# A change to a kernel

A Trainium2 kernel in Tile. Each change is traced through the code before it is run; then its result is given, and at the end why.

## The inputs

From the reference program:

~~~python
kernel_name = 'mk_conv_attn_hybrid_d2_conv_nhwc128_65abf6'
~~~

The reference program's inputs, by name, type and shape:

~~~text
x: float32 [16, 56, 56, 128]
L0_conv_w_qkv: float32 [128, 384]
L0_conv_pos_emb: float32 [13, 13]
L0_conv_w_out: float32 [128, 128]
L0_conv_b_out: float32 [128]
L1_attn_W: float32 [384, 128]
L1_attn_b: float32 [384]
L1_ffn_W: float32 [128, 128]
L1_ffn_V: float32 [128, 128]
L1_ffn_gamma: float32 [128]
L1_ffn_beta: float32 [128]
~~~

## The kernel

This version passes the check below. Parts that the changes do not touch are left out, as marked.

~~~python
import heapq
import random
from contextlib import ExitStack
import concourse.bass as bass
import concourse.tile as tile
from concourse import mybir
from concourse.masks import make_identity, make_upper_triangular
from concourse._compat import with_exitstack
F32 = mybir.dt.float32
AF = mybir.ActivationFunctionType
ALU = mybir.AluOpType
AX = mybir.AxisListType
WS = 7
DISP = 3
NEG = -1e30
HEADS, HD = 4, 32
U_ORDER = (7, 0, 1, 2, 3, 4, 5, 6)
KB = 7
WARM = 12
TOL2 = 2.0 ** -38
KEYS = ('f', 'a', 'k')
class Buf:
    def __init__(self, tag):
        self.tag = tag
        self.place = None
class Step:
    def __init__(self, engine, cost, rank, emit, after, takes, drops, lag):
        self.engine, self.cost, self.rank, self.emit = engine, cost, rank, emit
        self.takes, self.drops, self.lag = takes, drops, lag
        self.tiles = False
        self.then = []
        self.missing = 0
        for a in after:
            if a is not None:
                a.then.append(self)
                self.missing += 1
class Plan:
    HOP = 0.06
    MARGIN = 0.12
    PASSES = 200
    AHEAD = (30.0, 20.0, 10.0, 5.0)
    SWITCH = 0.1
    NEAR = 3.0
    def __init__(self, bufs):
        self.bufs = dict(bufs)
        self.steps = []
    def step(self, engine, cost, rank, emit, after=(), takes=(), drops=(), lag=None):
        if isinstance(cost, tuple):
            cost, lag = cost
        lag = cost if lag is None else lag
        if engine not in ("PE", "SP"):
            lag += self.MARGIN
        s = Step(engine, cost, rank, emit, after, takes, drops, lag)
        s.n = len(self.steps)
        self.steps.append(s)
        return s
    def run(self, missing, then, rank, gate, begin=None, done=None):
        events, ready, busy, tiles = [], {}, {}, {}
        start = [None] * len(self.steps)
        n = 0
        def push(t, kind, s):
            nonlocal n
            n += 1
            heapq.heappush(events, (t, n, kind, s))
# ... lines 65 to 125 left out
        def begin(s):
            takes = [d for d in s.takes if d not in where]
            tags = [d.tag for d in takes]
            if any(len(left[tag]) < tags.count(tag) for tag in tags):
                return False
            for d in takes:
                where[d], before = left[d.tag].pop(0)
                if before is not None:
                    behind.setdefault(s.n, []).extend(users[before])
            return True
        def done(s):
            for d in s.drops:
                count[d] -= 1
                if not count[d]:
                    left[d.tag].append((where[d], d))
# ... lines 141 to 148 left out
        if any(t is None for t in start):
# ... lines 150 to 164 left out
    def emit(self):
# ... lines 166 to 181 left out
        start, self.span, where, _ = best
        for d, place in where.items():
            d.place = place
        for s in sorted(self.steps, key=lambda s: start[s.n]):
            s.emit()
# ... lines 187 to 206 left out
):
    nc = tc.nc
    B, H, W, C = x.shape
    P = 128
    T = H * W
    NCH = P // 4
    CH = T // NCH
    CK = P
    G = 4
    GT = G * CK
    GROUPS = [(t0, [CK] * G) for t0 in range(0, T - GT + 1, GT)]
    GROUPS.append((T // GT * GT, [T % GT]))
    assert T % GT == CK // 2
    NG = len(GROUPS)
    assert (H + DISP) ** 2 + GT <= 8 * 512 and H % NG == 0 and T % NCH == 0 and CH % KB == 0
    SIDE = H + DISP
    NW = W // WS
    WT = WS * WS
    UT = NW * WT
    NU = H // WS
    const = ctx.enter_context(tc.tile_pool(name="const", bufs=1))
    dram = ctx.enter_context(
        tc.tile_pool(name="dram", bufs=1, space=bass.MemoryType.DRAM)
    )
    NJ = CH // KB
    NQ = B // 4
    NS = 8
    x3_d = dram.tile([B * T, C], F32, name="x3_d")
    xs_d = dram.tile([NJ, P, B - 1, KB, NCH], F32, name="xs_d")
    xn_d = {
        key: dram.tile([B - 1, NG - 1, 4, P, P], F32, name=f"xn{key}_d") for key in KEYS
    }
    hold = ctx.enter_context(tc.tile_pool(name="hold", bufs=1))
    xt_bufs = [hold.tile([P, G * NG, C], F32, name=f"xt_buf{i}") for i in range(3)]
    xw_bufs = [hold.tile([P, NU, 512], F32, name=f"xw_buf{i}") for i in range(2)]
    oT_buf0 = hold.tile([P, NU, 512], F32, name="oT_buf0")
    spare = [hold.tile([P, G * NG, C], F32, name=f"spare{i}") for i in range(2)]
    staged = hold.tile([P, CH, NCH], F32, name="staged")
    def group_tokens(g):
        return GROUPS[g][0], GROUPS[g][0] + sum(GROUPS[g][1])
    def chunks_of(g, xt):
        return xt[: GROUPS[g][1][0], G * g : G * g + len(GROUPS[g][1]), :]
    def whole_chunks(g, xt):
        return xt[:, G * g : G * g + len(GROUPS[g][1]), :]
    def tokens_of(g, image):
        t0, t1 = group_tokens(g)
        return image[t0:t1].rearrange("(k p) c -> p k c", p=GROUPS[g][1][0])
    def load_group(b, xt, g, engine):
        engine.dma_start(
            chunks_of(g, xt), tokens_of(g, x[b].rearrange("h w c -> (h w) c"))
        )
    TB = T // 32
    def block_part(to, q):
        return flat(to)[32 * q : 32 * (q + 1), 0:T].rearrange("p (t c) -> p t c", c=32)
    def load_blocks(b, to, q):
        nc.sync.dma_start(
            block_part(to, q),
            x[b]
            .rearrange("h w c -> (h w) c")
            .rearrange("(t p) c -> p t c", p=32)[:, :, 32 * q : 32 * (q + 1)],
        )
    def load_xs(to, m, first, last):
        nc.sync.dma_start(
            to.rearrange("p n c -> p (n c)").rearrange("p (b f) -> p b f", b=B)[
                :, first:last
            ],
            xs_d[m, :, first:last].rearrange("p b k n -> p b (k n)"),
        )
    def last_xs(to, m):
        part = to.rearrange("p n c -> p (n c)").rearrange(
            "p (b k n) -> p b k n", b=B, k=KB
        )[:, B - 1]
        nc.gpsimd.tensor_copy(part, staged[:, KB * m : KB * (m + 1), :])
    def flat(to):
        dims = " ".join("abc"[: len(to.shape) - 1])
        return to.rearrange(f"p {dims} -> p ({dims})")
    def load_x3(to, m, first, last):
        src = x3_d.rearrange("(g q j) c -> q g (j c)", q=P, j=CH)
        nc.sync.dma_start(
            flat(to)[:, 0 : NQ * KB * C].rearrange("p (g f) -> p g f", g=NQ)[
                :, first:last
            ],
            src[:, first:last, KB * C * m : KB * C * (m + 1)],
        )
    s0 = ExitStack()
    front = s0.enter_context(tc.tile_pool(name="front", bufs=1))
    ident = const.tile([P, P], F32, name="ident")
    make_identity(nc, ident)
    mhalf = const.tile([P, 1], F32, name="mhalf")
    nc.gpsimd.memset(mhalf, -0.5)
    mean_sb = front.tile([P, P], F32, name="mean_sb")
    nc.gpsimd.memset(mean_sb, 1.0 / C)
    pb_sb = front.tile([P, WT], F32, name="pb_sb")
# ... lines 300 to 302 left out
    def constant(name, shape, src, queue=nc.sync, pool=front):
        to = pool.tile(shape, F32, name=name)
        queue.dma_start(to, src)
        return to
    gavg_sb = constant("gavg_sb", [P, P], group_avg)
    wqkv_sb = constant("wqkv_sb", [P, 3 * P], w_qkv)
    wmask_sb = constant("wmask_sb", [P, 2, NW, WT], win_mask)
    nc.sync.dma_start(pb_sb[0:WT, :], pos_bias)
    nc.sync.dma_start(pb_sb[64 : 64 + WT, :], pos_bias)
    wout_sb = constant("wout_sb", [P, P], w_out)
    bout_sb = constant("bout_sb", [P, C], b_out.partition_broadcast(P))
    raw = front.tile([P, GT], F32, name="raw")
# ... lines 315 to 319 left out
    causal_sb = front.tile([P, P], F32, name="causal_sb")
# ... lines 321 to 324 left out
    bqk_neg = front.tile([P, 2], F32, name="bqk_neg")
    bqk_one = front.tile([P, 2], F32, name="bqk_one")
    awc_sb = front.tile([P, 3 * P], F32, name="awc_sb")
    fwTc_sb = front.tile([P, P], F32, name="fwTc_sb")
    bst = const.tile([P, B * NS, 6], F32, name="bst")
    def stir(to, n):
        for _ in range(n):
            nc.tensor.matmul(to, ident, ident, start=True, stop=True)
    with ExitStack() as s1:
        keep = s1.enter_context(tc.tile_pool(name="keep", bufs=1))
        work = s1.enter_context(tc.tile_pool(name="work", bufs=2))
        small = s1.enter_context(tc.tile_pool(name="small", bufs=4))
        def bank(buf, p, *dims):
            n = 1
            for m in dims:
                n *= m
            v = banks[buf.place][:p, 0:n]
            return v.rearrange("p (a b) -> p a b", a=dims[0]) if len(dims) > 1 else v
        owned = {}
        def own(buf, *shape):
            key = buf.tag, buf.place
            if key == ("A", 0):
                return raw.rearrange("p (k c) -> p k c", k=G)
            if key not in owned:
                owned[key] = keep.tile(list(shape), F32, name=f"{buf.tag}_{buf.place}")
            return owned[key]
        AT_SPARE = {"xm": 0, "xp": 3}
        def at_spare(buf):
            k = AT_SPARE[buf.tag] + buf.place
            if k >= NG:
                return flat(xw_bufs[k - NG])[:, NU * 512 - GT :]
            return flat(spare[1])[:, GT * k : GT * (k + 1)]
        NQ2 = 64 + WT
        psum = bass.MemoryType.PSUM
        ps = s1.enter_context(tc.tile_pool(name="ps", bufs=1, space=psum))
        BK = 512
        pairs = [ps.tile([P, 2, BK], F32, name=f"pair{i}") for i in range(2)]
        banks = [ps.tile([P, BK], F32, name=f"bank{i}") for i in range(3)]
        state_bank = ps.tile([P, C + 1], F32, name="state_bank")
        for pair in pairs:
            nc.vector.memset(pair, 0.0)
        p_bufs = []
        for i in range(2):
            pb = keep.tile([P, 2, NW, 64], F32, name=f"p_buf{i}")
            nc.gpsimd.memset(pb[..., WT:], 0.0)
            p_bufs.append(pb)
        x_bufs = []
        for i in range(2):
            if i:
                xb = flat(oT_buf0)[:, NU * 512 - 64 * NW :]
                xb = xb.rearrange("p (w k) -> p w k", w=NW)
            else:
                xb = keep.tile([P, NW, 64], F32, name=f"x_buf{i}")
            nc.gpsimd.memset(xb[..., WT:], 0.0)
            x_bufs.append(xb)
        q_bufs = []
        for i in range(2):
            qb = keep.tile([P, UT], F32, name=f"q_buf{i}")
            q_bufs.append(qb)
        v_bufs = []
        for i in range(2):
            vb = keep.tile([P, G, C + 1], F32, name=f"v_buf{i}")
# ... lines 387 to 391 left out
        plan = Plan(
            {
# ... lines 394 to 404 left out
                "s": 2,
                "pT": 1,
                "xn": 1,
                "xnT": 1,
# ... lines 409 to 417 left out
        SLOT = 13.0
        LEAD = 2.6
        made = {}
        def with_bias():
            wm = wmask_sb.rearrange("p a w k -> p (a w) k")
            nc.vector.tensor_tensor(
                wm, wm, pb_sb.unsqueeze(1).to_broadcast([P, 2 * NW, WT]), ALU.add
            )
        def biases_qk():
            nc.vector.tensor_scalar(bqk_neg, bqk_sb, -1.0, None, ALU.mult)
            nc.vector.tensor_scalar(bqk_one, bqk_sb, 1.0, None, ALU.add)
        def centre(w, to, n, after):
            o, bc = {}, Buf("b")
            def means():
                o["pc"] = bank(bc, P, n)
                nc.tensor.matmul(o["pc"], mean_sb, w, start=True, stop=True)
            def less():
                nc.vector.tensor_tensor(to, w, o["pc"], ALU.subtract)
                nc.vector.tensor_scalar(to, to, float(C) ** 0.5, None, ALU.mult)
            s = plan.step("PE", 0.7, -1.0, means, [after], takes=[bc])
            return plan.step("DVE", 1.2, -1.0, less, [s], drops=[bc, weights])
        weights = Buf("A")
        s = issued = plan.step("SP", 0.1, -1.0, lambda: None, takes=[weights], lag=19.0)
        made["mask"] = plan.step("DVE", 1.6, -1.0, with_bias, [s])
        made["bqk"] = plan.step("DVE", 0.3, 0.5, biases_qk, [s])
        made["awc"] = centre(awT_sb, awc_sb, 3 * P, s)
        made["fwTc"] = centre(fwT_sb, fwTc_sb, P, s)
        def load(b, rank, paced):
            t = {"xt": xt_bufs[b % 3]}
            bufs = [Buf(f"xt{NG * (b % 3) + g}") for g in range(NG)]
            if b == 0:
                first = plan.step("SP", 0.1, rank, lambda: None, takes=bufs)
                parts = []
                for g in range(NG):
                    parts.append(
                        plan.step(
                            "SP", 0.1, rank, lambda: None, [first], lag=4.8 + 0.8 * g
                        )
                    )
                loads[b] = parts
                return t, bufs, parts
            parts = []
            for g in range(NG):
                after = [issued] if b < 3 else [loads[b - 3][g]]
                if b == 2:
                    def touch(g=g):
                        nc.gpsimd.memset(t["xt"][0:1, G * g, 0:1], 0.0)
# ... lines 465 to 469 left out
                def emit(g=g):
                    load_group(b, t["xt"], g, nc.sync)
                parts.append(
                    plan.step(
                        "SP",
# ... lines 475 to 477 left out
                        after,
                        takes=[bufs[g]],
                        lag=6.0 if b < 3 else 5.0,
                    )
                )
            loads[b] = parts
            return t, bufs, parts
        loads = {}
        def load_turned(b, rank):
            buf = Buf("spare")
            parts = []
            for q in range(4):
                parts.append(
                    plan.step(
                        "SP",
                        2.4,
                        rank + q,
                        lambda q=q: load_blocks(b, spare[0], q),
                        [issued, *parts[-1:]],
                        takes=[buf],
                        lag=12.0 if b < 3 else 7.0,
                    )
                )
            return buf, parts
        def transpose_group(pt, xg):
            for cc in range(xg.shape[1]):
                nc.tensor.transpose(
                    pt[:, CK * cc : CK * (cc + 1)], xg[:, cc, :], ident
                )
        def part(g, full, mini):
            return full if g < NG - 1 else mini
        def held_by(steps, t0, t1):
            return steps[t0 // GT : (t1 - 1) // GT + 1]
        def image_rows(xw_buf):
            return flat(xw_bufs[xw_buf.place])[:, 0 : SIDE * SIDE].rearrange(
                "p (y c) -> p y c", y=SIDE
            )
        def turned(b, t, loaded, xw_buf, rank):
# ... lines 516 to 519 left out
            R = H // NG
# ... lines 521 to 524 left out
                def turn_rows(j=j):
                    n = R * W
                    nc.vector.transpose(
                        image_rows(xw_buf)[:, R * j : R * (j + 1), 0:W],
                        flat(spare[0])[:, n * j : n * (j + 1)],
                    )
# ... lines 531 to 542 left out
            for g in range(0 if b else NG):
                bt = Buf("b")
                rk = rank + SLOT * 6.0 * g / NG
                def turn(g=g, bt=bt):
                    t0, t1 = group_tokens(g)
                    xg = whole_chunks(g, t["xt"])
                    pt = bank(bt, P, CK * xg.shape[1])
                    o[g] = pt[:, 0 : t1 - t0]
                    transpose_group(pt, xg)
                def copy(g=g):
                    xw = image_rows(xw_buf)
                    t0, t1 = group_tokens(g)
                    at = t0
                    while at < t1:
                        y, c = divmod(at, W)
                        m = 0 if c else (t1 - at) // W
                        n = m * W if m else min(W - c, t1 - at)
                        src = o[g][:, at - t0 : at - t0 + n]
                        if m:
                            src = src.rearrange("p (y c) -> p y c", y=m)
                            nc.scalar.copy(xw[:, y : y + m, 0:W], src)
                        else:
                            nc.scalar.copy(xw[:, y, c : c + n], src)
                        at += n
                pe = plan.step(
                    "PE",
                    part(g, (0.44, 0.60), (0.11, 0.28)),
                    rk,
                    turn,
                    [loaded[g]],
                    takes=[bt, xw_buf],
                )
                cp = plan.step(
                    "ACT",
                    part(g, (0.58, 0.71), (0.15, 0.28)),
                    rk,
                    copy,
                    [pe],
                    drops=[bt],
# ... lines 582 to 584 left out
            for j in range(NG):
                def stat(j=j):
                    if o["st"] is None:
                        o["st"] = small.tile(
                            [P, NG, 6], F32, tag="gst", name=f"gst_{b}", bufs=2
                        )
                    rows = image_rows(xw_buf)[:, R * j : R * (j + 1), 0:W]
                    nc.vector.bn_stats(o["st"][:, j, :], rows)
# ... lines 593 to 604 left out
            def again():
                xw = image_rows(xw_buf)
                nc.gpsimd.tensor_copy(xw[:, 0:H, W:SIDE], xw[:, 0:H, 0:DISP])
                nc.gpsimd.tensor_copy(xw[:, H:SIDE, :], xw[:, 0:DISP, :])
            def mean():
                o["mv"] = small.tile([P, 2], F32, tag="mv", name=f"mv_{b}", bufs=2)
                nc.vector.bn_aggr(o["mv"], o["st"].rearrange("p g s -> p (g s)"))
            def group_mean():
                if b == 0:
                    stir(state_bank[:, 0:P], 6)
                o["pg"] = bank(bg, P, 1)
                nc.tensor.matmul(o["pg"], gavg_sb, o["mv"][:, 0:1], start=True, stop=True)
            def spread():
                o["gm"] = small.tile([P, 1], F32, tag="gm", name=f"gm_{b}", bufs=2)
                nc.vector.tensor_scalar(o["gm"], o["pg"], -1.0, None, ALU.mult)
                d = small.tile([P, 1], F32, tag="gd", name=f"gd_{b}", bufs=2)
                nc.vector.tensor_scalar(d, o["pg"], o["mv"][:, 0:1], None, ALU.subtract)
                o["q"] = small.tile([P, 1], F32, tag="gq", name=f"gq_{b}", bufs=2)
                nc.vector.tensor_scalar(
                    o["q"], d, d, o["mv"][:, 1:2], ALU.mult, ALU.add
                )
            def group_var():
                if b == 0:
                    stir(state_bank[:, 0:P], 3)
                o["pv"] = bank(bv, P, 1)
                nc.tensor.matmul(o["pv"], gavg_sb, o["q"], start=True, stop=True)
            def eps():
                o["ve"] = small.tile([P, 1], F32, tag="gve", name=f"gve_{b}", bufs=2)
                nc.vector.tensor_scalar(o["ve"], o["pv"], 1e-5, None, ALU.add)
            def root():
                o["rs"] = small.tile([P, 1], F32, tag="grs", name=f"grs_{b}", bufs=2)
                nc.gpsimd.tensor_tensor(o["rs"], o["ve"], mhalf, ALU.pow)
            def shift():
                if b == 0:
                    stir(state_bank[:, 0:P], 6)
                o["nb"] = small.tile([P, 1], F32, tag="gnb", name=f"gnb_{b}", bufs=2)
                nc.gpsimd.tensor_tensor(o["nb"], o["gm"], o["rs"], ALU.mult)
            s = plan.step("DVE", (0.26, 0.35), rk, mean, stats)
            s = plan.step("PE", (0.15, 0.29), rk, group_mean, [s], takes=[bg])
            s = plan.step("DVE", (0.49, 0.57), rk, spread, [s], drops=[bg])
            s = plan.step("PE", (0.16, 0.32), rk, group_var, [s], takes=[bv])
            s = plan.step("DVE", (0.06, 0.15), rk, eps, [s], drops=[bv])
            s = plan.step("POOL", (0.52, 0.55), rk, root, [s])
# ... lines 648 to 650 left out
        def row_parts(u):
            y0 = WS * u + DISP
            if y0 + WS <= H:
                return ((0, y0, WS),)
            return ((0, y0, H - y0), (H - y0, 0, WS - (H - y0)))
        last_turn = [None, None]
        last_score = [None, None]
        last_value = [None, None]
        def window_row(b, u, i, o, t, taken, normed, xw_buf, oT_buf, rank):
            n = f"{b}_{u}"
            d = {}
            bq, bk, bv = Buf("b"), Buf("b"), Buf("b")
            kT, v, s, pT = Buf("kT"), Buf("v"), Buf("s"), Buf("pT")
            asc, apt, apa = Buf("a"), Buf("a"), Buf("a")
            qT = q_bufs[i % 2]
            pr = p_bufs[i % 2]
            nb = 2 * NW
            def gather_windows():
                y = DISP + WS * u
                d["xk"] = x_bufs[i % 2]
                nc.scalar.activation(
                    d["xk"][:, :, 0:WT].rearrange("p w (i j) -> p w i j", i=WS),
                    image_rows(xw_buf)[:, y : y + WS, DISP:SIDE].rearrange(
                        "p i (w j) -> p w i j", w=NW
                    ),
                    AF.Identity,
                    bias=o["nb"],
                    scale=o["rs"],
                )
            def proj(j, key, buf):
                xk = d["xk"][:, :, 0:WT]
                d[key] = bank(buf, P, NW, WT)
                nc.tensor.matmul(
                    d[key], wqkv_sb[:, j * P : (j + 1) * P], xk, start=True, stop=True
                )
            def q_out():
                nc.scalar.activation(
                    qT,
                    d["pq"].rearrange("p w k -> p (w k)"),
                    AF.Copy,
                    scale=HD**-0.5,
                )
            def k_out():
                d["kT"] = own(kT, P, UT)
                nc.scalar.copy(d["kT"], d["pk"].rearrange("p w k -> p (w k)"))
            def values():
                d["pv"] = bank(bv, P, NW // 2, P)
                for w2 in range(NW // 2):
                    nc.tensor.matmul(
                        d["pv"][:, w2, :],
                        d["xk"][:, 2 * w2 : 2 * w2 + 2, :].rearrange(
                            "p w k -> p (w k)"
                        ),
                        wqkv_sb[:, 2 * P : 3 * P],
                        start=True,
                        stop=True,
                    )
            def v_out():
                d["v"] = own(v, P, NW // 2, P)
                nc.scalar.copy(d["v"], d["pv"])
            def scores():
                sc = pairs[asc.place]
                d["sc"] = sc
                for w in range(NW):
                    for hh in range(2):
                        for hp in range(2):
                            r = HD * (2 * hp + hh)
                            nc.tensor.matmul(
                                sc[64 * hh : 64 * hh + WT, hp, w * WT : (w + 1) * WT],
                                qT[r : r + HD, w * WT : (w + 1) * WT],
                                d["kT"][r : r + HD, w * WT : (w + 1) * WT],
                                start=True,
                                stop=True,
                            )
            def masked():
                d["s"] = own(s, P, 2, NW, WT)
                mask = wmask_sb[:, 1 if u == NU - 1 else 0]
                nc.vector.tensor_tensor(
                    d["s"].rearrange("p h w k -> p h (w k)"),
                    d["sc"][:, :, 0:UT],
                    mask.rearrange("p w k -> p (w k)")
                    .unsqueeze(1)
                    .to_broadcast([P, 2, UT]),
                    ALU.add,
                )
                d["sf"] = d["s"].rearrange("p h w k -> p (h w) k")
            def maxima():
                d["mx"] = small.tile([P, nb], F32, tag="mx", name=f"mx_{n}")
                nc.vector.tensor_reduce(d["mx"], d["sf"], AX.X, ALU.max)
            def minus():
                nc.gpsimd.tensor_tensor(
                    d["sf"],
                    d["sf"],
                    d["mx"].unsqueeze(2).to_broadcast([P, nb, WT]),
                    ALU.subtract,
                )
            prf = pr.rearrange("p h w k -> p (h w) k")[:, :, 0:WT]
            def expo():
                nc.scalar.activation(prf, d["sf"], AF.Exp)
            def sums():
                d["sm"] = small.tile([P, nb], F32, tag="sm", name=f"sm_{n}")
                nc.vector.tensor_reduce(d["sm"], prf, AX.X, ALU.add)
                d["rc"] = small.tile([P, nb], F32, tag="rc", name=f"rc_{n}")
                nc.vector.reciprocal(d["rc"], d["sm"])
            def scaled():
                nc.gpsimd.tensor_tensor(
                    prf, prf, d["rc"].unsqueeze(2).to_broadcast([P, nb, WT]), ALU.mult
                )
            def turn():
                pt = pairs[apt.place].rearrange("p h (w q) -> p h w q", w=NW // 2)
                d["pt"] = pt
                for hp in range(2):
                    for w2 in range(NW // 2):
                        nc.tensor.transpose(
                            pt[:, hp, w2, 0:NQ2],
                            pr[0:NQ2, hp, 2 * w2 : 2 * w2 + 2, :].rearrange(
                                "p w k -> p (w k)"
                            ),
                            ident[0:NQ2, 0:NQ2],
                        )
            def turn_out():
                d["pT"] = own(pT, P, 2, NW // 2, P)
                nc.scalar.copy(d["pT"][..., 0:NQ2], d["pt"][..., 0:NQ2])
            def mix():
                pa = pairs[apa.place]
                d["pa"] = pa
                for w2 in range(NW // 2):
                    for h in range(HEADS):
                        for par in range(2):
                            a = 64 * par
                            nc.tensor.matmul(
                                pa[HD * h : HD * (h + 1), par, w2 * WT : (w2 + 1) * WT],
                                d["v"][a : a + WT, w2, HD * h : HD * (h + 1)],
                                d["pT"][
                                    a : a + WT, h // 2, w2, 64 * (h % 2) : 64 * (h % 2) + WT
                                ],
                                start=True,
                                stop=True,
                            )
            def mix_out():
                if "oT" not in t:
                    t["oT"] = flat(oT_buf0)
                rows = t["oT"][:, DISP : DISP + T].rearrange(
                    "p (y w q j) -> p q w y j", y=H, w=NW // 2, q=2
                )
                first = t["oT"][:, 0:T].rearrange("p (y c) -> p y c", y=H)
                last = NW // 2 - 1
                for par in range(2):
                    src = d["pa"][:, par, 0 : UT // 2].rearrange(
                        "p (w i j) -> p w i j", w=NW // 2, i=WS
                    )
                    for i0, y0, m in row_parts(u):
                        at, ys = slice(i0, i0 + m), slice(y0, y0 + m)
                        pieces = [(rows[:, 0, :, ys], src[:, :, at])]
# ... lines 805 to 811 left out
                        for to, piece in pieces:
                            nc.scalar.copy(to, piece)
            st = plan.step
            xk = st("ACT", (0.48, 0.59), rank, gather_windows, [*taken, *normed, last_value[i % 2]], drops=[xw_buf])
            pq = st("PE", (0.67, 0.83), rank, lambda: proj(0, "pq", bq), [xk, last_score[i % 2]], takes=[bq])
            q = st("ACT", (0.48, 0.59), rank, q_out, [pq], drops=[bq])
            pk = st("PE", (0.67, 0.83), rank, lambda: proj(1, "pk", bk), [pq], takes=[bk])
            k = st("ACT", (0.48, 0.59), rank, k_out, [pk], takes=[kT], drops=[bk])
            pv = st("PE", (0.89, 1.06), rank, values, [pk], takes=[bv])
            last_value[i % 2] = pv
            vo = st("ACT", (0.48, 0.59), rank, v_out, [pv], takes=[v], drops=[bv])
            sc = st("PE", (0.88, 0.95), rank, scores, [q, k, last_turn[i % 2]], takes=[asc], drops=[kT])
            last_score[i % 2] = sc
            m = st("DVE", (0.88, 0.97), rank, masked, [sc, None if b else made["mask"]], takes=[s], drops=[asc])
            m = st("DVE", (0.87, 0.96), rank, maxima, [m])
            m = st("POOL", (1.47, 1.51), rank, minus, [m])
            e = st("ACT", (0.77, 0.88), rank, expo, [m], drops=[s])
            m = st("DVE", (1.17, 1.26), rank, sums, [e])
            m = st("POOL", (1.48, 1.52), rank, scaled, [m])
            tu = st("PE", (0.77, 0.94), rank, turn, [m], takes=[apt])
            last_turn[i % 2] = tu
            tu = st("ACT", (0.81, 0.92), rank, turn_out, [tu], takes=[pT], drops=[apt])
            mi = st("PE", (0.74, 0.81), rank, mix, [tu, vo], takes=[apa], drops=[pT, v])
            sc.tiles = mi.tiles = True
            cost = (0.91, 1.04) if u < NU - 1 else (1.47, 1.65)
            return st("ACT", cost, rank, mix_out, [mi], takes=[oT_buf], drops=[apa])
        last_pd = [[], []]
        chain = {"state": None, "kept": None, "buf": None, "project": None, "a": None, "f": None, "k": None}
        def blocks_moved(key, b, g):
            return key in KEYS and b < B - 1 and g < NG - 1
        def through_dram(key, b, g, src, xp, rank, after, drops):
            there = xn_d[key][b, g]
            runs = there.rearrange("s (q i) r -> i (s q) r", q=4)
            def away():
                nc.sync.dma_start(
                    there.rearrange("s p r -> p s r"),
                    src().rearrange("p (s r) -> p s r", s=4),
                )
            def back():
                for s4 in range(4):
                    to = at_spare(xp)[32 * s4 : 32 * (s4 + 1)]
                    if key == "k":
                        to = to.rearrange("i (n c) -> i n c", c=32)
                        part = runs[:, :, 32 * s4 : 32 * (s4 + 1)]
                    else:
                        to = to.rearrange("i (q r) -> i q r", q=4)
                        part = there[s4].rearrange("(q i) r -> i q r", q=4)
                    nc.sync.dma_start(to, part)
            s = plan.step("SP", 0.7, rank, away, after, drops=drops, lag=5.5)
            return plan.step("SP", 1.6, rank, back, [s], takes=[xp], lag=5.5 + (0.5 if key == "k" else 0.0))
        def layer_scale(t, g, d, key, rank, after, to, drops=()):
# ... lines 863 to 867 left out
            def stats():
                st6 = small.tile([P, G, 6], F32, tag="lst", name=f"lst_{n}")
                d["st"] = st6[:np, :nk]
                for cc in range(nk):
                    nc.vector.bn_stats(d["st"][:, cc, :], xg[:, cc, :])
            def join():
                s6 = d["st"].rearrange("p c s -> p s c")
                dm = small.tile([P, G], F32, tag="ld", name=f"ld_{n}")[:np, :nk]
                v = small.tile([P, G], F32, tag="lv", name=f"lv_{n}")[:np, :nk]
# ... lines 877 to 881 left out
                rs = small.tile([P, G], F32, tag="lrs", name=f"lrs_{n}")
# ... lines 883 to 886 left out
            def scale():
                if blocks:
# ... lines 889 to 895 left out
                    return
                d["xn"] = own(xn, P, G, C)[:, :nk]
                (nc.vector if end else nc.gpsimd).tensor_tensor(
                    d["xn"][:np],
# ... lines 900 to 902 left out
                )
            def turn():
                if end:
                    stir(state_bank[:, 0:P], 7 if nk > 1 else 3)
                pt = bank(bt, P, nk * CK)
                d["pt"] = pt[:, 0 : nk * np]
                transpose_group(pt, d["xn"])
            def out():
                d["xT"] = own(to, P, GT)
                nc.scalar.copy(d["xT"][:, : nk * np], d["pt"])
            def turn_blocks():
                d["xT"] = own(to, P, GT)
                nc.vector.transpose(
                    d["xT"].rearrange("p (k s i) -> p k s i", k=G, s=4),
                    at_spare(xp).rearrange("p (q k c) -> p k q c", q=4, k=G),
                )
# ... lines 919 to 921 left out
            cost = part(g, (1.01, 1.05), (0.36, 0.40))
            sc = plan.step(
                "DVE" if end else "POOL",
                part(g, (0.68, 0.77), (0.20, 0.28)) if end else cost,
# ... lines 926 to 931 left out
            if blocks:
                s = through_dram(key, t["b"], g, lambda: d["xm"], xp, rank, [sc], [xn])
                s = plan.step(
                    "DVE",
# ... lines 936 to 942 left out
                chain[key] = s
                return s, sc
            s = plan.step(
                "PE",
                part(g, (0.44, 0.60), (0.11, 0.28)),
                rank,
                turn,
                [sc],
                takes=[bt],
                drops=[xn],
# ... lines 953 to 962 left out
            chain[key] = s
            return s, sc
        def store(b, g, t, done, xt_buf, rank):
            def emit():
                nc.sync.dma_start(
                    tokens_of(g, x3_d[T * b : T * (b + 1)]), chunks_of(g, t["xt"])
                )
# ... lines 970 to 980 left out
        def token_group(b, g, i, t, turned_x, rows_done, oT_buf, xt_buf, rank):
# ... lines 982 to 989 left out
            def plus_bias():
                nc.gpsimd.tensor_tensor(
                    xg,
                    xg,
                    bout_sb[:np].unsqueeze(1).to_broadcast([np, nk, C]),
                    ALU.add,
                )
            def project():
                po = bank(bo, P, nk, C)
                d["po"] = po[:np]
                for cc in range(nk):
                    nc.tensor.matmul(
                        po[:, cc, :],
                        t["oT"][:, t0 + CK * cc : t0 + CK * (cc + 1)],
                        wout_sb,
                        start=True,
                        stop=True,
                    )
            def plus_attention():
                nc.vector.tensor_tensor(xg, d["po"], xg, ALU.add)
            bo = Buf("b")
            s0 = st("POOL", part(g, (1.23, 1.27), (0.40, 0.45)), rank - SLOT, plus_bias, [turned_x, None if b else issued])
            s1 = st(
                "PE",
                part(g, (0.89, 1.05), (0.22, 0.38)),
                rank,
# ... lines 1016 to 1024 left out
            def feature(j):
                key = f"f{j}"
                bp, r, f = Buf("b"), Buf("r"), Buf(key)
                def proj():
                    d[f"p{j}"] = bank(bp, P, nt)
                    nc.tensor.matmul(
                        d[f"p{j}"],
                        awc_sb[:, j * P : (j + 1) * P],
                        d["xT"][:, :nt],
                        start=True,
                        stop=True,
                    )
                def relu():
                    d[f"r{j}"] = own(r, P, GT)[:, :nt]
                    nc.scalar.activation(
                        d[f"r{j}"],
                        d[f"p{j}"],
                        AF.Relu,
                        bias=bqk_neg[:, j : j + 1],
                        scale=-1.0,
                    )
                def expo():
                    nc.scalar.activation(d[f"r{j}"], d[f"r{j}"], AF.Exp, scale=-1.0)
                def larger():
                    d[key] = own(f, P, GT)
                    nc.vector.scalar_tensor_tensor(
                        d[key][:, :nt],
                        d[f"p{j}"],
                        bqk_one[:, j : j + 1],
                        d[f"r{j}"],
                        ALU.add,
                        ALU.max,
                    )
                p = st("PE", part(g, (0.86, 1.02), (0.17, 0.33)), rank, proj, [xo, *first], takes=[bp], drops=[xnT])
                s = st("ACT", part(g, (0.58, 0.69), (0.22, 0.31)), rank, relu, [p], takes=[r])
                s = st("ACT", part(g, (0.53, 0.63), (0.16, 0.26)), rank, expo, [s])
# ... lines 1061 to 1064 left out
            def chunk(f, cc):
                return f[:, CK * cc : CK * (cc + 1)]
            def values():
                pv = bank(bv, P, nk, C)
                d["pv"] = pv[:np]
                for cc in range(nk):
                    nc.tensor.matmul(
                        pv[:, cc, :],
                        chunk(d["xT"], cc),
                        awc_sb[:, 2 * P : 3 * P],
                        start=True,
                        stop=True,
                    )
            def v_out():
                nc.vector.tensor_tensor(
                    v1[:np, :nk, 0:C],
                    d["pv"],
                    bv_sb[:np].unsqueeze(1).to_broadcast([np, nk, C]),
                    ALU.add,
                )
# ... lines 1085 to 1087 left out
            def turn_k():
                d["pk"] = bank(bk, P, nk, C)
                for cc in range(nk):
                    nc.tensor.transpose(d["pk"][:, cc, :], chunk(d["f1"], cc), ident)
            def k_out():
                d["k"] = own(k, P, G, C)
                nc.scalar.copy(d["k"], d["pk"])
            def turn_blocks():
                d["k"] = own(k, P, G, C)
                nc.vector.transpose(d["k"].rearrange("p k c -> p (k c)"), at_spare(xp))
# ... lines 1098 to 1114 left out
            def products():
                d["pA"] = bank(bA, P, nk, np)
                for cc in range(nk):
                    nc.tensor.matmul(
                        d["pA"][:, cc, :],
                        chunk(d["f1"], cc),
                        chunk(d["f0"], cc)[:, :np],
                        start=True,
                        stop=True,
                    )
            def A_out():
                d["A"] = own(A, P, G, CK)[:, :nk]
                nc.vector.tensor_tensor(
                    d["A"][:, :, :np],
                    d["pA"],
                    causal_sb[:, :np].unsqueeze(1).to_broadcast([P, nk, np]),
                    ALU.mult,
                )
# ... lines 1133 to 1135 left out
            def attend(cc):
                c = G * g + cc
                if cc == 0:
                    d["pn"] = pairs[apn.place]
                to = d["pn"][:, cc // 2, (C + 1) * (cc % 2) : (C + 1) * (cc % 2 + 1)]
                if c > 0:
                    nc.tensor.matmul(
                        to, chunk(d["f0"], cc), t["states"][c], start=True, stop=False
                    )
                nc.tensor.matmul(
                    to, d["A"][:, cc, :], v1[:, cc, :], start=c == 0, stop=True
                )
            def gather(cc):
                c = G * g + cc
                if c == 0:
                    t["pd"] = state_bank
                nc.tensor.matmul(
                    t["pd"],
                    d["k"][:, cc, :],
                    v1[:, cc, :],
                    start=c == 0,
                    stop=True,
                    skip_group_check=True,
                )
            def copy_state(cc, buf):
                c = G * g + cc
                state = own(buf, P, C + 1)
                nc.scalar.copy(state, t["pd"])
                t.setdefault("states", {})[c + 1] = state
# ... lines 1165 to 1201 left out
            def divisors():
                na, ni = max(nk // 2, 1), min(nk, 2)
                pn4 = d["pn"][:np, 0:na, 0 : ni * (C + 1)].rearrange(
                    "p a (i c) -> p a i c", i=ni
                )
                d["pn4"] = pn4
                den = small.tile([P, 2, 2], F32, tag="den", name=f"den_{n}")
                den = den[:np, 0:na, 0:ni]
                nc.vector.tensor_scalar(den, pn4[:, :, :, C], 1e-6, None, ALU.add)
                rd = small.tile([P, 2, 2], F32, tag="rd", name=f"rd_{n}")
                d["rd"] = rd[:np, 0:na, 0:ni]
                nc.vector.reciprocal(d["rd"], den)
            def divided():
                d["at"] = own(A, P, G, C)[:np, :nk]
                for cc in range(nk):
                    nc.scalar.activation(
                        d["at"][:, cc, :],
                        d["pn4"][:, cc // 2, cc % 2, 0:C],
                        AF.Copy,
                        scale=d["rd"][:, cc // 2, cc % 2 : cc % 2 + 1],
                    )
            def update():
                nc.gpsimd.tensor_tensor(xg, xg, d["at"], ALU.add)
# ... lines 1225 to 1231 left out
            def whole():
                d["pw"] = bank(bw, P, nt)
                nc.tensor.matmul(d["pw"], fwTc_sb, df["xT"][:, :nt], start=True, stop=True)
# ... lines 1235 to 1261 left out
        def store_inputs(b, t, done, rank):
            def emit():
                nc.sync.dma_start(
                    xs_d[:, :, b].rearrange("m p k n -> p m (k n)"),
                    t["xsT"].rearrange("p (m k) n -> p m (k n)", k=KB),
                )
            return plan.step(
                "SP", 4.0, rank, emit, done, drops=[t["xs_buf"]], lag=8.0
            )
        bss = []
        most = (B - 1) / B
        bma = const.tile([P, 2], F32, name="bma")
        def most_stats():
            n = (B - 1) * NS
            nc.vector.bn_aggr(bma, bst[:, 0:n].rearrange("p g s -> p (g s)"))
            nc.vector.tensor_scalar(
                bma[:, 1:2], bma[:, 1:2], most, 1e-5, ALU.mult, ALU.add
            )
        stored, xs_stored, turns = {}, [], None
        for b in range(B):
# ... lines 1282 to 1310 left out
            R = NCH // NS
            for j in range(NS):
                def batch_stats(b=b, j=j, t=t):
                    nc.vector.bn_stats(
                        bst[:, b * NS + j, :], t["xsT"][:, :, R * j : R * (j + 1)]
                    )
# ... lines 1317 to 1333 left out
        def fetch(kind, m, first, last, after, tag=None):
            def emit():
                if tag is not None and tag[:2] == "xt":
                    ahead[kind][m] = xt_bufs[int(tag[2:])]
                elif tag in ("spare0", "spare1"):
                    ahead[kind][m] = spare[int(tag[5:])]
                elif tag is not None:
                    ahead[kind][m] = {
                        "xw": xw_bufs,
                        "oT": [oT_buf0],
                    }[tag][takes[0].place]
                (load_xs if kind == "xs" else load_x3)(ahead[kind][m], m, first, last)
# ... lines 1346 to 1356 left out
        def x3_until(b):
            return [s for c in range(b) for s in stored[c]]
        def xs_until(b):
            return xs_stored[:b]
# ... lines 1361 to 1366 left out
        before = [s for b in range(B - 3, B) for s in loads[b]]
# ... lines 1368 to 1380 left out
        def sigmoid_table():
            nc.scalar.activation(early, mhalf, AF.Sigmoid)
        early = const.tile([P, 1], F32, name="early")
# ... lines 1384 to 1386 left out
        bmb = const.tile([P, 2], F32, name="bmb")
        nc.vector.bn_aggr(bmb, bst[:, (B - 1) * NS :].rearrange("p g s -> p (g s)"))
        bd = const.tile([P, 1], F32, name="bd")
        nc.vector.tensor_tensor(bd, bmb[:, 0:1], bma[:, 0:1], ALU.subtract)
        bvar = const.tile([P, 1], F32, name="bvar")
# ... lines 1392 to 1394 left out
        bq = const.tile([P, 1], F32, name="bq")
        nc.vector.scalar_tensor_tensor(bq, bd, most / B, bd, ALU.mult, ALU.mult)
        bsc = const.tile([P, 1], F32, name="bsc")
        nc.vector.tensor_tensor(bsc, bq, bvar, ALU.add)
        nc.gpsimd.tensor_tensor(bsc, bsc, mhalf, ALU.pow)
        bmean = const.tile([P, 1], F32, name="bmean")
# ... lines 1401 to 1404 left out
        bsh = const.tile([P, 1], F32, name="bsh")
# ... lines 1406 to 1408 left out
    SEG = NCH
    GB = B // 2
# ... lines 1411 to 1414 left out
    with ExitStack() as s2:
        rin = s2.enter_context(tc.tile_pool(name="rin", bufs=1))
        ryo = s2.enter_context(tc.tile_pool(name="ryo", bufs=2))
        y0 = rin.tile([P, B, SEG], F32, name="y0")
        yend = rin.tile([P, B, SEG], F32, name="yend")
        nc.gpsimd.memset(y0, 0.0)
        psum = bass.MemoryType.PSUM
        ps_s = s2.enter_context(tc.tile_pool(name="ps_s", bufs=1, space=psum))
        ps_o = s2.enter_context(tc.tile_pool(name="ps_o", bufs=2, space=psum))
        z_bufs = [
            ps_s.tile([P, 2, GB, SEG], F32, name=f"z_buf{i}") for i in range(6)
# ... lines 1426 to 1437 left out
        stir(ps_o.tile([P, P], F32, tag="o", name="stirred"), 12)
# ... lines 1439 to 1443 left out
        xs_ring += [rin.tile([P, G * NG, C], F32, name=f"xs_ring{i}") for i in range(2)]
        x3_ring = [ahead["x3"][m] for m in range(3)]
        x3_ring += [rin.tile([P, NQ, KB, C], F32, name=f"x3_ring{i}") for i in range(2)]
        NX, N3 = len(xs_ring), len(x3_ring)
        def xs_of(m):
            to = ahead["xs"][m] if m >= NJ - 2 else xs_ring[m % NX]
            return to.rearrange("p n c -> p (n c)").rearrange(
                "p (b k n) -> p b k n", b=B, k=KB
            )
        def x3_of(m):
            to = flat(x3_ring[m % N3])[:, 0 : NQ * KB * C]
            return to.rearrange("p (g k c) -> p g k c", g=NQ, k=KB)
# ... lines 1456 to 1470 left out
        def step(z, y_prev, y):
            if y_prev is not None:
                nc.tensor.matmul(
                    z, fvT_sb, y_prev, start=False, stop=True, skip_group_check=True
                )
            nc.scalar.activation(y, z, AF.Sigmoid, bias=bsh)
        def segments(n, prev):
# ... lines 1478 to 1485 left out
            def load_inputs(m):
                if m not in ahead["xs"] or n != "a" and m < NJ - 2:
                    load_xs(xs_ring[m % NX], m, 0, B - 1)
                    last_xs(xs_ring[m % NX], m)
            def load_layer(m):
                first = NQ - 1 if n == "a" and m in ahead["x3"] else 0
                load_x3(x3_ring[m % N3], m, first, NQ)
            blocks = {}
            def turned_half(at, h):
                m, k = at
                y = blocks[at]
                if h == 0:
                    blocks["po"] = ps_o.tile([P, NQ, C], F32, tag="o", name=f"pot_{n}{m}_{k}")
                for q in range(NQ // 2 * h, NQ // 2 * (h + 1)):
                    nc.tensor.transpose(
                        blocks["po"][:, q, :],
                        y[:, 4 * q : 4 * (q + 1), :].rearrange("p b s -> p (b s)"),
                        ident,
                    )
# ... lines 1505 to 1528 left out
            for p, (j, ns, slot, warming) in enumerate(pairs):
                y = ryo.tile([P, 2, B, SEG], F32, tag="y", name=f"y_{n}_{p}")
# ... lines 1531 to 1565 left out
        d = ryo.tile([P, 2, B, SEG], F32, tag="y", name="seam")[:, 0, :, 0 : SEG - 1]
# ... lines 1567 to 1571 left out
        cnt = rin.tile([P, 1], F32, name="seam_count")
        nc.vector.tensor_reduce(cnt, d, AX.XY, ALU.add)
        ones = rin.tile([P, 1], F32, name="ones")
        nc.vector.memset(ones, 1.0)
        pc = ps_o.tile([1, 1], F32, tag="o", name="pc")
        nc.tensor.matmul(pc, cnt, ones, start=True, stop=True)
        bad = rin.tile([1, 1], mybir.dt.int32, name="bad")
# ... lines 1579 to 1628 left out
def _program(arrays):
    import concourse.bacc as bacc
    nc = bacc.Bacc("TRN2", target_bir_lowering=False, num_devices=1)
    args = [
        nc.dram_tensor(n, a.shape, mybir.dt.from_np(a.dtype), kind="ExternalInput").ap()
        for n, a in arrays.items()
    ]
    shape = arrays["in_x_dram"].shape
    args.append(nc.dram_tensor("out_0_dram", shape, F32, kind="ExternalOutput").ap())
    with tile.TileContext(nc) as tc:
        tile_conv_attn_hybrid(tc, *args)
    return nc
def kernel(**inputs):
    from concourse.bass_utils import run_bass_kernel_spmd as run
    arrays = _arrays(inputs)
    r = run(_program(arrays), [arrays], core_ids=[0])
    return r.results[0]["out_0_dram"]
~~~

## The check

Each version is built for the chip and then run in the instruction-level simulator with its race detector on. The run must end, and the outputs must be finite and agree with the reference within bounds. A version can fail by a data race, a semaphore race, a deadlock, NaN or inf, wrong values, a read of memory that it has not written, or a refusal by the build. The simulator fills memory that was never written with NaN and refuses most reads of bytes that still belong to an earlier tile. Tile gives a tile its slot at its first write; tiles of one tag take their slots in the order in which the code first writes them, while other ready work may be reordered; a deadlock over slots is found when the kernel is built.

## Change 1, to the kernel above

~~~diff
--- before.py
+++ after.py
@@ -493,7 +493,7 @@
                         2.4,
                         rank + q,
                         lambda q=q: load_blocks(b, spare[0], q),
-                        [issued, *parts[-1:]],
+                        [issued, *(parts[-1:] if b > 1 else [])],
                         takes=[buf],
                         lag=12.0 if b < 3 else 7.0,
                     )
@@ -759,18 +759,23 @@
             def turn():
                 pt = pairs[apt.place].rearrange("p h (w q) -> p h w q", w=NW // 2)
                 d["pt"] = pt
-                for hp in range(2):
-                    for w2 in range(NW // 2):
-                        nc.tensor.transpose(
-                            pt[:, hp, w2, 0:NQ2],
-                            pr[0:NQ2, hp, 2 * w2 : 2 * w2 + 2, :].rearrange(
-                                "p w k -> p (w k)"
-                            ),
-                            ident[0:NQ2, 0:NQ2],
-                        )
+                for w2 in range(NW // 2):
+                    for hp in range(2):
+                        for hh in range(2):
+                            q, bank2 = 64 * hh, (hp + hh) % 2
+                            nc.tensor.transpose(
+                                pt[:, bank2, w2, q : q + WT],
+                                pr[q : q + WT, bank2, 2 * w2 : 2 * w2 + 2, :].rearrange(
+                                    "p w k -> p (w k)"
+                                ),
+                                ident[q : q + WT, q : q + WT],
+                            )
             def turn_out():
                 d["pT"] = own(pT, P, 2, NW // 2, P)
-                nc.scalar.copy(d["pT"][..., 0:NQ2], d["pt"][..., 0:NQ2])
+                def heads(v):
+                    v = v.rearrange("p h w (i q) -> p (h w) i q", i=2)
+                    return v[..., 0:WT]
+                nc.scalar.copy(heads(d["pT"]), heads(d["pt"]))
             def mix():
                 pa = pairs[apa.place]
                 d["pa"] = pa
@@ -828,11 +833,11 @@
             e = st("ACT", (0.77, 0.88), rank, expo, [m], drops=[s])
             m = st("DVE", (1.17, 1.26), rank, sums, [e])
             m = st("POOL", (1.48, 1.52), rank, scaled, [m])
-            tu = st("PE", (0.77, 0.94), rank, turn, [m], takes=[apt])
-            last_turn[i % 2] = tu
-            tu = st("ACT", (0.81, 0.92), rank, turn_out, [tu], takes=[pT], drops=[apt])
+            tu = st("PE", (0.40, 0.50), rank, turn, [m], takes=[apt])
+            last_turn[i % 2] = tp = tu
+            tu = st("ACT", (0.72, 0.83), rank, turn_out, [tu], takes=[pT], drops=[apt])
             mi = st("PE", (0.74, 0.81), rank, mix, [tu, vo], takes=[apa], drops=[pT, v])
-            sc.tiles = mi.tiles = True
+            sc.tiles = mi.tiles = tp.tiles = True
             cost = (0.91, 1.04) if u < NU - 1 else (1.47, 1.65)
             return st("ACT", cost, rank, mix_out, [mi], takes=[oT_buf], drops=[apa])
         last_pd = [[], []]
~~~

### Trace

1. The diff, hunk by hunk.
- Hunk 1, `load_turned`: the planner list `after` loses `parts[-1:]` for b ≤ 1. It touches the four `load_blocks` DMAs into `spare[0]` and Buf "spare".
- Hunk 2a, `turn`: one transpose per (hp, w2) over partitions 0:NQ2 becomes two, over `q : q + WT` with q = 0 or 64. It reads `pr` and `ident` and writes `pairs[apt.place]`, bank index `bank2`.
- Hunk 2b, `turn_out`: the ScalarE copy from `pt` to `pT` now covers columns 0:49 and 64:113 of each 128-column block, in place of 0:113.
- Hunk 3: costs of `turn` and `turn_out` change, and the `turn` step gets `tiles = True`.

2. Shapes. `assert T % GT == CK // 2` with GT = 512, and `pt` views 512 columns as `w=NW // 2` blocks copied into `own(pT, P, 2, NW // 2, P)`. So q = 128, NW // 2 = 4, NW = 8, W = 56, T = 3136 = 6·512 + 64, which meets the assert. WT = 49, NQ2 = 113, UT = 392. `pairs[i]` is [128, 2, 512] fp32: 2 × 2 KiB, two banks, index 1 selecting the bank. `pr` is [128, 2, 8, 64].

3. Hunk 1. Can the four loads collide once unchained? `block_part(to, q)` writes `flat(to)[32 * q : 32 * (q + 1), 0:T]`: partitions 0–31, 32–63, 64–95, 96–127, disjoint. All four carry `takes=[buf]` with one Buf; `begin` filters with `takes = [d for d in s.takes if d not in where]`, so the first to begin takes the place and the other three take nothing. The steps still wait on `issued`. Do the readers in `turned` still follow all four parts? Their `after` list is in the lines left out of `turned`; it is not guessed. The function still returns `parts` whole, and the ranks `rank + q` are unchanged. The edges are planner edges that set emission order; semaphores come from Tile's tracking of `spare[0]`.

4. Hunk 2a, run by hand for w2 = 0:
- hp 0, hh 0: q 0, bank2 0, out `pt[:, 0, 0, 0:49]`, in `pr[0:49, 0, 0:2, :]`.
- hp 0, hh 1: q 64, bank2 1, out `pt[:, 1, 0, 64:113]`, in `pr[64:113, 1, 0:2, :]`.
- hp 1, hh 0: q 0, bank2 1, out `pt[:, 1, 0, 0:49]`, in `pr[0:49, 1, 0:2, :]`.
- hp 1, hh 1: q 64, bank2 0, out `pt[:, 0, 0, 64:113]`, in `pr[64:113, 0, 0:2, :]`.
All four (bank, q) pairs appear once. For w2 = 2 the columns are 256:305 and 320:369; for w2 = 3, 384:433 and 448:497, below 512. Source and destination use the same `bank2`, and input partition q + j lands in column q + j, as in the old form. The values in columns 0:49 and 64:113 are the same as before.

5. Operand legality. The input is [49, 128] (two windows × 64), the identity [49, 49], the output [128, 49] fp32 in PSUM starting at partition 0. Input and identity both start at partition q, 0 or 64. The Trainium skill, "TensorE: Matmul & The Clock Gate", says the row tile position follows the start partition of the two SBUF operands, at 0, 32, 64 or 96; both values qualify. `ident[64:113, 64:113]` is a diagonal block, hence an identity. The pad columns of `pr` are written by `nc.gpsimd.memset(pb[..., WT:], 0.0)` and columns 0:49 by `expo` on all 128 partitions. No refusal by the build follows from these operands.

6. Hunk 2b. `heads` gives [128, 8, 2, 49] on both sides: three free dims, steps 128, 64, 1. It reads exactly the columns that step 4 writes. Does `mix` read a column no longer copied? It reads `d["pT"][a : a + WT, h // 2, w2, 64 * (h % 2) : 64 * (h % 2) + WT]`: columns 0:49 for h = 0, 2 and 64:113 for h = 1, 3. Columns 49:64 of `pT` are now never written and never read. Columns 49:64 of `pt` keep older data; `masked` reads `d["sc"][:, :, 0:UT]` over all partitions, bytes first written by `nc.vector.memset(pair, 0.0)` in the same tile, finite as before.

7. PSUM banks and row tiles. The old transposes all started at partition 0 with K = 113: one row tile. The new ones have K = 49 from partition 0 or from 64: two different row tiles, each writing 128 output partitions, so all four quadrants of the bank. The issue sequence of (row, bank) is (0, 0), (64, 1), (0, 1), (64, 0), then for the next w2 (0, 0) again. Do neighbours from different row tiles share a bank?
- 1st → 2nd: rows 0 and 64, banks 0 and 1. Different banks.
- 2nd → 3rd: rows 64 and 0, both bank 1, partitions 0–127 both.
- 3rd → 4th: rows 0 and 64, banks 1 and 0. Different banks.
- 4th → next 1st: rows 64 and 0, both bank 0.
Over 16 transposes, 7 adjacent pairs put two row tiles into one bank and the same quadrants, 49 fp32 columns each.

8. Does anything order those pairs? The Trainium skill, "PSUM — Partial Sum Buffer", says different row tiles may not access one bank at the same time, that software must synchronise them, and that such a pair, of one tiling mode and in one bank × quadrant, raises the collision error at four or more fp32 columns. The TensorE page cited in step 5 has matmuls start and end in program order, yet tiles on different row groups run concurrently a few ns apart, so queue order does not separate them. Tile gives two TensorE instructions queue order only, so no data dependency adds a wait. `turn` emits the 16 transposes back to back with nothing between.

9. How do the existing tiled steps avoid this? In `scores`, r = 32·(2·hp + hh): rows 0 and 32 both go to bank 0, but to partitions 0:49 and 64:113, different quadrants; rows 64 and 96 go to bank 1 likewise. In `mix`, row a = 0 writes only bank `par` = 0 and row 64 only bank 1. Each keeps a bank × quadrant to one row tile. The new `turn` gives each bank both rows on all quadrants, whichever order the loops take.

10. Hunk 3. The costs move the plan and the places of Buf "a"; `takes` and `drops` are unchanged, and `last_turn[i % 2]` still holds the PE step. `tiles` is consumed in `run`, whose lines are left out. It is a flag on a whole step, and the printed `emit` calls `s.emit()` once per step, so it places nothing between the transposes inside `turn`.

11. Weighing. Values, coverage, first writes and operands close in steps 4 to 6; hunks 1 and 3 alter only emission order and the places of Bufs. The one fault is in steps 7 and 8: unordered TensorE writes from row tiles 0 and 64 into one bank × quadrant, present on every schedule, first met at the second and third transposes of the first `turn` of image 0. The forecast is a failure reported as a data race, a PSUM bank conflict.

Verdict before the run: it fails with a data race (chance of passing: 20 in 100).

### Result

The version failed with a data race.

~~~text
PsumBankConflict: PSUM bank conflict (core 0): PE WRITE(pair0_145) and the earlier PE WRITE(pair0_145) both use PSUM bank 1, partitions 0-31, and nothing orders them: the earlier instruction is PE instruction #134 and engine PE is only synchronized with PE instructions through #123. PSUM collision: two Tensor Engine matmuls from different row tiles (stationary operands at SBUF partitions 64 and 0, tiling mode 64x128) write the same PSUM bank quadrant (partitions 0-127 and 0-127) without ordering. The PE array runs different row tiles of one tiling mode concurrently; on trn2 this is NRT error 1004 (PSUM_COLLISION) at 4 or more fp32 columns per matmul and silently wrong sums at 1-2 columns.
Prior Instruction I-412 :  PE Matmult out=[dt.float32@pair0_145_set+576:[[1024, 128], [1, 49]]] in=[dt.float32@ident_80_set+8256:[[128, 49], [1, 49]], dt.float32@p_buf0_153_set+66048:[[1024, 49], [1, 128]]] start_tensor_calc=True stop_tensor_calc=True is_transpose=True tile_size=(64, 128) tile_position=(64, 0) 
Current Instruction I-413 :  PE Matmult out=[dt.float32@pair0_145_set+512:[[1024, 128], [1, 49]]] in=[dt.float32@ident_80_set:[[128, 49], [1, 49]], dt.float32@p_buf0_153_set+512:[[1024, 49], [1, 128]]] start_tensor_calc=True stop_tensor_calc=True is_transpose=True tile_size=(64, 128) tile_position=(0, 0) 
~~~

## Trying a fix

Steps 7 and 8 found it: instructions I-412 (row 64, byte +576) and I-413 (row 0, +512) are the second and third transposes of `turn`, both in `pair0`, bank 1. Each row tile needs its own bank: index by `hh`, with `hp` choosing the column block, and `mix` following.

~~~diff
--- before.py
+++ after.py
@@ -763,8 +763,8 @@
                     for hp in range(2):
                         for hh in range(2):
-                            q, bank2 = 64 * hh, (hp + hh) % 2
+                            q, col = 64 * hh, 64 * hp
                             nc.tensor.transpose(
-                                pt[:, bank2, w2, q : q + WT],
-                                pr[q : q + WT, bank2, 2 * w2 : 2 * w2 + 2, :].rearrange(
+                                pt[:, hh, w2, col : col + WT],
+                                pr[q : q + WT, hp, 2 * w2 : 2 * w2 + 2, :].rearrange(
                                     "p w k -> p (w k)"
                                 ),
@@ -788,5 +788,5 @@
                                 d["v"][a : a + WT, w2, HD * h : HD * (h + 1)],
                                 d["pT"][
-                                    a : a + WT, h // 2, w2, 64 * (h % 2) : 64 * (h % 2) + WT
+                                    a : a + WT, h % 2, w2, 64 * (h // 2) : 64 * (h // 2) + WT
                                 ],
                                 start=True,
~~~

Row 0 now writes only bank 0 and row 64 only bank 1, for every `w2`. Head h = 2·hp + hh then lies in bank h % 2 at column 64·(h // 2), which `mix` reads; `turn_out` copies the same columns. The new risk is a swapped head, which would give wrong values. The emission order under hunk 1 rests partly on left-out lines, and the run stopped before testing it fully. Passing is likely. Chance of passing: 90 in 100.

The patched version passed the check.

The run confirms the patched version passes; it was not run on a chip. The patch cures the fault: each row tile keeps its own bank in every `turn`, no wait is added and the split into 49-row transposes stays. It gives up only the old head layout of `pT`. In the try, "byte +576" is false: in `pair0_145_set+576:[[1024, 128], [1, 49]]` offsets count fp32 elements. Hunk 1 was not tested alone.

## Why change 1 failed

The rule that decides the case is in the message and in the Trainium skill, "PSUM — Partial Sum Buffer": different row tiles of one tiling mode run concurrently, and unordered writes from them into one bank × quadrant collide. Before the change, every transpose of `turn` read `pr[0:NQ2, ...]` from partition 0, one row tile, for which queue order is enough.

A chip would be harmed too: both sources give error 1004 at 4 or more fp32 columns (not run on a chip).

The trace in hindsight. Steps 7 and 8 decided it and hold: step 7's count of 7 adjacent pairs recounts as 4 + 3, and the message confirms step 8, that nothing orders such a pair. It also bears out step 5, that the build accepts the operands. Steps 3 and 10 rested partly on left-out lines of `turned` and `run`; the patched version keeps both edits, so neither fails the check there. The message does not name the image, so "first `turn` of image 0" is likely, given `p_buf0` and w2 = 0.

To carry over. When a matmul or PE transpose is split into pieces whose SBUF operands start at different partitions, list (row tile, PSUM bank, quadrants) for every piece. Check that no bank × quadrant receives unordered writes from two row tiles of one tiling mode, even at disjoint columns.
